# A change to a kernel

A Trainium2 kernel in raw Bass. Each change is traced through the code before it is run; then its result is given, and at the end why.

## The inputs

The reference program's inputs, by name, type and shape:

~~~text
x: float32 [8, 30, 30, 512]
L0_conv_w_q: float32 [512, 512]
L0_conv_b_q: float32 [512]
L0_conv_w_k: float32 [512, 512]
L0_conv_b_k: float32 [512]
L0_conv_w_v: float32 [512, 512]
L0_conv_b_v: float32 [512]
L0_conv_w_o: float32 [512, 512]
L0_conv_b_o: float32 [512]
L0_conv_dist_bias: float32 [60, 8]
L0_conv_dir_bias: float32 [16, 8]
L0_conv_ln1_g: float32 [512]
L0_conv_ln1_b: float32 [512]
L0_conv_w1: float32 [512, 2048]
L0_conv_b1: float32 [2048]
L0_conv_w2: float32 [2048, 512]
L0_conv_b2: float32 [512]
L0_conv_ln2_g: float32 [512]
L0_conv_ln2_b: float32 [512]
~~~

## The kernel

This version passes the check below. Parts that the changes do not touch are left out, as marked.

~~~python
from contextlib import ExitStack
import concourse.bass as bass
from concourse import mybir
F32 = mybir.dt.float32
F32R = mybir.dt.float32r
I32 = mybir.dt.int32
ALU = mybir.AluOpType
ACT = mybir.ActivationFunctionType
P = 128
IMAGES, GRID, D = 8, 30, 512
S = GRID * GRID
NH = 8
DK = D // NH
FF = 2048
KC = D // P
PAIRS = NH // 2
FC = FF // P
LN_EPS = 1e-5
DISTS, DIRS = 60, 16
ROWS = 4
TILE = ROWS * GRID
TILES = -(-GRID // ROWS)
LAST = S - (TILES - 1) * TILE
SPAD = TILES * TILE
HALF = S // 2
SHIFTS = GRID + ROWS * (TILES - 1) + 2
UROWS, UCOLS = SHIFTS + ROWS - 1, 2 * GRID - 1
WINDOW = SHIFTS * GRID
SCALE = DK ** -0.5
def tile_rows(t):
    return TILE if t < TILES - 1 else LAST
def prepare(nc, dram, x_hi, x_lo, wv, v, k_hi1, q_hi2, ident, spread):
    with ExitStack() as ctx:
        def sb(name, shape, dt=F32):
            return ctx.enter_context(nc.sbuf_tensor(name, shape, dt))
        def sem(name):
            return ctx.enter_context(nc.semaphore(name))
        CH = 413
        NCH = UROWS * UCOLS // CH
# ... lines 40 to 44 left out
        u_ps = ctx.enter_context(nc.psum_tensor("u_ps", [P, 4, 512], F32))
# ... lines 46 to 57 left out
        with nc.Block() as block:
            @block.sync
            def _(sp):
                sp.dma_start(table[0:DISTS, :], dram["dist_bias"]).then_inc(table_landed, 16)
                sp.dma_start(table[DISTS:DISTS + DIRS, :], dram["dir_bias"]).then_inc(table_landed, 16)
                sp.dma_start(onehot[:, :], dram["displacement_onehot"]).then_inc(table_landed, 16)
                for i, name in enumerate(("w_q", "w_k")):
                    for k in range(KC):
                        sp.dma_start(qk_split[:, :, i, 1, k].bitcast(F32),
                                     dram[name][k * P:(k + 1) * P, :].rearrange("p (c n) -> p c n", c=PAIRS))\
                          .then_inc(raw_landed[i], 16)
                with sp.Fori(0, KC) as k:
                    sp.dma_start(wv[:, 1, bass.ds(k, 1)].rearrange("p a n -> p (a n)").bitcast(F32),
                                 dram["w_v"][bass.ds(k * P, P), :]).then_inc(raw_landed[2], 16)
                with sp.Fori(0, KC) as k:
                    sp.dma_start(x_lo[:, bass.ds(k, 1)].rearrange("p a n -> p (a n)").bitcast(F32),
                                 dram["x_t"][bass.ds(k * P, P), 0:S]).then_inc(first_x_landed, 16)
                sp.wait_ge(u_copied, NCH)
                for w in range(GRID):
                    sp.dma_start(dram["skew"][:, w].rearrange("h (r c) -> h r c", c=GRID),
                                 u_view[:, :, GRID - 1 - w:2 * GRID - 1 - w]).then_inc(skew_stored, 16)
                sp.wait_ge(skew_stored, 16 * GRID)
            @block.scalar
            def _(act):
                for i in range(2):
                    act.wait_ge(raw_landed[i], 16 * KC)
                    for c in range(PAIRS):
                        nc.scalar.activation(qk_split[:, c, i, 0], qk_split[:, c, i, 1].bitcast(F32),
                                             ACT.Copy).then_inc(w_hi_done, 1)
                act.wait_ge(raw_landed[2], 16 * KC)
                nc.scalar.activation(wv[:, 0], wv[:, 1].bitcast(F32), ACT.Copy).then_inc(w_hi_done, 1)
                act.wait_ge(first_x_landed, 16 * KC)
                for k in range(KC):
                    nc.scalar.activation(x_hi[:, k], x_lo[:, k].bitcast(F32), ACT.Copy).then_inc(x_hi_done, 1)
                act.wait_ge(w_lo_done, 2 * PAIRS)
                act.dma_start(dram["qk_weights"].rearrange("c p n -> p c n"),
                              qk_split[:, :, :, :, :, :].rearrange("p c i s k n -> p c (i s k n)").bitcast(F32)).then_inc(split_stored, 16)
                act.wait_ge(split_stored, 16)
            @block.vector
            def _(dve):
                for j in range(NCH):
                    dve.wait_ge(u_ready, j + 1)
                    nc.vector.tensor_copy(u_sb[:, j * CH:(j + 1) * CH], u_ps[0:NH, j % 4, 0:CH]).then_inc(u_copied, 1)
                n = 0
                for i in range(2):
                    for c in range(PAIRS):
                        n += 1
                        dve.wait_ge(w_hi_done, n)
                        nc.vector.tensor_tensor(qk_split[:, c, i, 1], qk_split[:, c, i, 1].bitcast(F32),
                                                qk_split[:, c, i, 0].bitcast(F32), ALU.subtract).then_inc(w_lo_done, 1)
                dve.wait_ge(w_hi_done, n + 1)
                nc.vector.tensor_tensor(wv[:, 1], wv[:, 1].bitcast(F32), wv[:, 0].bitcast(F32),
                                        ALU.subtract).then_inc(w_lo_done, 1)
                for k in range(KC):
                    dve.wait_ge(x_hi_done, k + 1)
                    nc.vector.tensor_tensor(x_lo[:, k], x_lo[:, k].bitcast(F32), x_hi[:, k].bitcast(F32), ALU.subtract)
            @block.gpsimd
            def _(pool):
                nc.gpsimd.memset(ident[:, :], 0.0).then_inc(constant_step, 1)
                nc.gpsimd.memset(spread[:, :, :], -1.0).then_inc(constant_step, 1)
                pool.wait_ge(constant_step, 2)
                nc.gpsimd.affine_select(out=ident[:, :], in_=ident[:, :], compare_op=ALU.not_equal, fill=1.0,
                                        base=0, pattern=[[-1, TILE]], channel_multiplier=1).then_inc(constant_step, 1)
                flat = spread[:, :, :].rearrange("p a n -> p (a n)")
                nc.gpsimd.affine_select(out=flat, in_=flat, compare_op=ALU.is_ge, fill=0.0, base=0,
                                        pattern=[[1, SPAD]], channel_multiplier=-TILE).then_inc(constant_step, 1)
                pool.wait_ge(constant_step, 4)
                nc.gpsimd.affine_select(out=flat, in_=flat, compare_op=ALU.is_ge, fill=0.0, base=TILE - 1,
                                        pattern=[[-1, SPAD]], channel_multiplier=TILE)
                for t in range(TILES):
                    nc.gpsimd.memset(v[:, t, :, DK:DK + 1], 1.0)
                nc.gpsimd.memset(q_hi2[:, :, S:SPAD].bitcast(F32), 0.0).then_inc(constant_step, 1)
                pool.wait_ge(constant_step, 5)
                nc.gpsimd.memset(k_hi1[DK:DK + TILES, :, :].bitcast(F32), 1.0)
            @block.tensor
            def _(pe):
                pe.wait_ge(table_landed, 48)
                for j in range(NCH):
                    if j >= 4:
                        pe.wait_ge(u_copied, j - 3)
                    nc.tensor.matmul(u_ps[0:NH, j % 4, 0:CH], table[:, :], onehot[:, j * CH:(j + 1) * CH],
                                     start=True, stop=True).then_inc(u_ready, 1)
def attention(nc, dram, images, x_hi, x_lo, wv, v, k_hi1, q_hi2, ident, spread):
    with ExitStack() as ctx:
        def sb(name, shape, dt=F32):
            return ctx.enter_context(nc.sbuf_tensor(name, shape, dt))
        def ps(name):
            return ctx.enter_context(nc.psum_tensor(name, [P, 2, 512], F32))
        def sem(name):
            return ctx.enter_context(nc.semaphore(name))
        STEPS = NH * TILES
        RING = 4
# ... lines 150 to 190 left out
        N = None
        FIRST = [[(N, N, N), (N, 0, N), (1, N, N), (2, N, 3), (4, N, N), (5, N, 6), (7, N, N), (N, N, N)],
                 [(N, N, N), (N, N, N), (N, 0, N), (1, N, N), (2, N, 3), (4, N, 5), (6, N, 7), (N, N, N)]]
        FIRST_V = [[], [], [0, 1], [2, 3], [4, 5], [6, 7], [], []]
        TURN_V = 6
        WEIGHED = [[0, 1, 1, 1, 1, 1, 1, 2], [1, 0, 1, 1, 1, 1, 1, 2]]
        def halves(a):
            return a.rearrange("p (t n) -> p t n", t=2)
        def window(h, rows, top):
            stop = top - S
            return halves(bias[0:rows, h, top:(stop if stop >= 0 else None):-1])
        def projected(h):
            return h // 2 + 1 if h % 2 == 0 and h // 2 + 1 < PAIRS else None
        def each_image(eng, image):
            with eng.Fori(0, images - 1) as b:
                image(b, True)
            image(images - 1, False)
# ... lines 208 to 211 left out
            def _(sp):
                for counted in from_one:
                    sp.sem_inc(counted, 1)
        with nc.Block() as block:
            @block.sync
            def _(sp):
                def load_pair(c):
                    sp.dma_start(w_qk[:, :, :, :, :].rearrange("p i s k n -> p (i s k n)").bitcast(F32),
                                 dram["qk_weights"][c]).then_inc(wqk_landed, 16)
                sp.dma_start(b_qk[:, 0], dram["b_q"]).then_inc(small_landed, 16)
                sp.dma_start(b_qk[:, 1], dram["b_k"]).then_inc(small_landed, 16)
                sp.dma_start(bv[:, :], dram["b_v"].to_broadcast([TILE, D])).then_inc(small_landed, 16)
                load_pair(0)
                for a in range(ROWS):
                    o = (ROWS - 1 - a) * GRID
                    sp.dma_start(bias[a * GRID:(a + 1) * GRID, :, :],
                                 dram["skew"][:, :, o:o + WINDOW].rearrange("h w n -> w h n")).then_inc(bias_landed, 16)
                def image(b, has_next):
                    for c in range(1, PAIRS):
                        sp.wait_ge(qk_ready, b * (2 * PAIRS) + (2 * c + 1))
                        load_pair(c)
                    if has_next:
                        sp.wait_ge(v_ready, b * TILES + (TILES + 1))
                        sp.wait_ge(qk_ready, b * (2 * PAIRS) + (2 * PAIRS + 1))
                        load_pair(0)
                        with sp.Fori(0, KC) as k:
                            sp.dma_start(x_lo[:, bass.ds(k, 1)].rearrange("p a n -> p (a n)").bitcast(F32),
                                         dram["x_t"][bass.ds(k * P, P), bass.ds(b * S + S, S)]).then_inc(x_landed, 16)
                each_image(sp, image)
            @block.gpsimd
            def _(pool):
                def lower_qk(b, h):
                    s, j, r = h % 2, h // 2 % 2, DK * (h % 2)
                    pool.wait_ge(hi_copied, b * NH + (h + 1))
                    nc.gpsimd.tensor_tensor(q_lom[0:DK, s, 0:S], q_f[r:r + DK, j], q_hi2[r:r + DK, s, 0:S].bitcast(F32),
                                            ALU.subtract).then_inc(q_lo_done, 1)
                    pool.wait_ge(q_lo_done, b * NH + (h + 1))
                    nc.gpsimd.tensor_tensor(k_hilo[DK:P, s], k_f[r:r + DK, j], k_hilo[r:r + DK, s].bitcast(F32),
                                            ALU.subtract).then_inc(lo_split, 1)
                    pool.wait_ge(lo_split, b * NH + (h + 2))
                def lower_x(b, k):
                    pool.wait_ge(x_upper_done, b * KC + (k + 1))
                    nc.gpsimd.tensor_tensor(x_lo[:, k], x_lo[:, k].bitcast(F32), x_hi[:, k].bitcast(F32),
                                            ALU.subtract).then_inc(x_split, 1)
                    pool.wait_ge(x_split, b * KC + (k + 2))
                def image(b, has_next):
                    lower_qk(b, 0)
                    for h in range(1, NH):
                        lower_qk(b, h)
                    if has_next:
                        for k in range(KC):
                            lower_x(b, k)
                each_image(pool, image)
            @block.scalar
            def _(act):
                def stage(b, i, c):
                    act.wait_ge(qk_ready, b * (2 * PAIRS) + (2 * c + i + 2))
                    act.wait_ge(lo_split, b * NH + max(2 * c - 1, 1))
                    src = st[0] if c == 0 and i == 1 else s1
                    out = halves(q_f[:, c % 2, S - 1::-1]) if i == 0 else halves(k_f[:, c % 2])
                    nc.scalar.activation(out, src[:, :, 0:HALF], ACT.Identity, bias=b_qk[:, i, c:c + 1],
                                         scale=SCALE if i == 0 else 1.0).then_inc(qk_staged, 1)
                def upper(b, h, part):
                    s, j, r = h % 2, h // 2 % 2, DK * (h % 2)
                    if part == 0:
                        act.wait_ge(qk_staged, b * (2 * PAIRS) + (2 * (h // 2) + 2))
                        act.wait_ge(scores_ready, b * STEPS + (1 + (TILES * (h - 1) if h else 0)))
                        nc.scalar.activation(q_hi2[0:DK, s, 0:S], q_f[r:r + DK, j], ACT.Copy)
                        nc.scalar.activation(k_hilo[0:DK, s], k_f[r:r + DK, j], ACT.Copy).then_inc(head_hi, 1)
                    else:
                        nc.scalar.activation(q_hi2[DK:P, s, 0:S], q_f[r:r + DK, j], ACT.Copy)
                        if r:
                            nc.scalar.activation(k_hilo[DK:P, s], k_f[r:r + DK, j], ACT.Copy)
                        nc.scalar.activation(k_hi1[0:DK, s], k_f[r:r + DK, j], ACT.Copy).then_inc(hi_copied, 1)
                def upper_x(b, k):
                    act.wait_ge(x_landed, b * (KC * 16) + KC * 16)
                    nc.scalar.activation(x_hi[:, k], x_lo[:, k].bitcast(F32), ACT.Copy).then_inc(x_upper_done, 1)
                def exponentials(b, h, t):
                    s = TILES * h + t
                    act.wait_ge(biased, b * STEPS + (s + 2))
                    a = probs[0:tile_rows(t), s % RING]
                    nc.scalar.activation(a, a, ACT.Exp).then_inc(exped, 1)
                def take_context(b, h):
                    act.wait_ge(pv_done, b * STEPS + (TILES * (h + 1) + 1))
                    act.wait_ge(ctx_stored, b * (NH * 32) + (h * 32 + 1))
                    nc.scalar.activation(halves(ctx_sb[:, S - 1::-1]), ct[0:DK + 1, :, 0:HALF], ACT.Copy).then_inc(ctx_copied, 1)
                def store_context(b, h):
                    act.wait_ge(ctx_copied, b * NH + (h + 2))
                    act.dma_start(dram["ctx"][h * DK:(h + 1) * DK, bass.ds(b * S, S)], ctx_sb[0:DK, :]).then_inc(ctx_stored, 16)
                    act.dma_start(dram["sums"][h:h + 1, bass.ds(b * S, S)], ctx_sb[DK:DK + 1, :]).then_inc(ctx_stored, 16)
# ... lines 302 to 304 left out
                def image(b, has_next):
# ... lines 306 to 309 left out
                    for h in range(NH):
                        if h + 1 < NH:
                            upper(b, h + 1, 0)
                        for t in range(TILES):
                            exponentials(b, h, t)
                            if t < 2 and projected(h):
                                stage(b, t, projected(h))
                            if h and t == (0 if projected(h) else 1):
                                take_context(b, h - 1)
                            if t == 2 and h:
                                store_context(b, h - 1)
                            if t == 2 and h + 1 < NH:
                                upper(b, h + 1, 1)
                            if has_next and h == NH - 2 and 3 <= t < 3 + KC:
                                upper_x(b, t - 3)
                    take_context(b, NH - 1)
                    store_context(b, NH - 1)
                each_image(act, image)
                act.wait_ge(ctx_stored, images * NH * 32 + 1)
            @block.vector
            def _(dve):
                def take_v(b, t):
                    dve.wait_ge(v_ready, b * TILES + (t + 2))
                    m = tile_rows(t)
                    nc.vector.tensor_tensor(v[0:m, t, :, 0:DK], st[(t // 2 + 1) % 2][0:m, t % 2, :].rearrange("p (h n) -> p h n", n=DK),
                                            bv[0:m, :].rearrange("p (h n) -> p h n", n=DK), ALU.add).then_inc(v_staged, 1)
                def first_max(b, h, t):
                    top = (SHIFTS - ROWS + 1 - ROWS * t) * GRID + GRID - 1
                    for n in range(2):
                        dve.wait_ge(first_ready, b * (2 * STEPS) + (2 * (TILES * h + t) + n + 1))
                        dve.sem_inc(first_seen, 1)
                        nc.vector.tensor_tensor_reduce(s1[0:TILE, n, 0:HALF], s1[0:TILE, n, 0:HALF], window(h, TILE, top)[:, n],
                                                       1.0, -3e38, ALU.add, ALU.max, half_maxima[:, n, t:t + 1]).then_inc(maxed, 1)
                def join_max(b, h):
                    dve.wait_ge(maxed, b * (2 * STEPS) + 2 * TILES * (h + 1))
                    nc.vector.tensor_tensor(maxima[:, :], half_maxima[:, 0], half_maxima[:, 1], ALU.max).then_inc(max_joined, 1)
                def spread_max(b, h):
                    dve.wait_ge(turned, b * NH + (h + 1))
                    a = s1[0:TILES, 0:1, 0:TILE].to_broadcast([TILES, TILES, TILE])
                    nc.vector.tensor_tensor(q_lom[DK:DK + TILES, h % 2, :].rearrange("p (a n) -> p a n", a=TILES),
                                            a, spread[:, :, :], ALU.mult).then_inc(max_spread, 1)
                def add_bias(b, h, t):
                    s, m = TILES * h + t, tile_rows(t)
                    dve.wait_ge(scores_ready, b * STEPS + (s + 2))
                    if s >= RING:
                        dve.wait_ge(pv_done, b * STEPS + (s - RING + 2))
                    top = ROWS * (TILES - 1 - t) * GRID + S - 1
                    nc.vector.tensor_tensor(halves(probs[0:m, s % RING, :]), st[s % 2][0:m, :, 0:HALF], window(h, m, top),
                                            ALU.add).then_inc(biased, 1)
                dve.wait_ge(small_landed, 48)
                dve.wait_ge(bias_landed, 16 * ROWS)
                def image(b, has_next):
                    dve.wait_ge(pv_done, b * STEPS + 1)
                    for t in range(TILES):
                        for i in FIRST_V[t]:
                            first_max(b, 0, i)
                        if t == TURN_V:
                            spread_max(b, 0)
                        take_v(b, t)
                        if t == TURN_V - 1:
                            join_max(b, 0)
                    for h in range(NH):
                        for t in range(TILES):
                            before, after, between = FIRST[projected(h) is not None][t] if h + 1 < NH else (N, N, N)
                            if t == TILES - 1 and h + 1 < NH:
                                spread_max(b, h + 1)
                            if before is not N:
                                first_max(b, h + 1, before)
                            add_bias(b, h, t)
                            for i in (after, between):
                                if i is not N:
                                    first_max(b, h + 1, i)
                            if t == TILES - 2 and h + 1 < NH:
                                join_max(b, h + 1)
                each_image(dve, image)
            @block.tensor
            def _(pe):
                def project(b, i, c):
# ... lines 388 to 398 left out
                    for k in range(KC):
                        for w, xs in ((0, x_hi), (0, x_lo), (1, x_hi)):
                            for n in range(2):
                                mm = nc.tensor.matmul(out[:, n, 0:HALF], w_qk[:, i, w, k, :],
                                                      xs[:, k, n * HALF:(n + 1) * HALF],
                                                      start=(k == 0 and w == 0 and xs is x_hi),
                                                      stop=(k == KC - 1 and w == 1))
                    mm.then_inc(qk_ready, 1)
                def project_v(b, t, between):
# ... lines 408 to 414 left out
                    for k in range(KC):
                        for xs, w in ((x_hi, 0), (x_hi, 1), (x_lo, 0)):
                            mm = nc.tensor.matmul(st[(t // 2 + 1) % 2][0:m, t % 2, :], xs[:, k, t * TILE:t * TILE + m], wv[:, w, k],
                                                  start=(k == 0 and xs is x_hi and w == 0),
                                                  stop=(k == KC - 1 and xs is x_lo))
                        if k == KC // 2 - 1 and between:
                            first_scores(b, 0, between[0])
                    mm.then_inc(v_ready, 1)
# ... lines 423 to 437 left out
                def turn_max(b, h):
                    pe.wait_ge(max_joined, b * NH + (h + 1))
                    nc.tensor.matmul(s1[0:TILES, 0, 0:TILE], maxima[:, :], ident[:, :], start=True, stop=True)\
                      .then_inc(turned, 1)
# ... lines 442 to 459 left out
                def weigh_values(b, h, t, h_next=None, between=None):
                    m, i = tile_rows(t), TILES * h + t
                    pe.wait_ge(exped, b * STEPS + (i + 1))
                    if t == 0:
                        pe.wait_ge(ctx_copied, b * NH + (h + 1))
                    for n in range(2):
                        mm = nc.tensor.matmul(ct[0:DK + 1, n, 0:HALF], v[0:m, t, h], probs[0:m, i % RING, n * HALF:(n + 1) * HALF],
                                              start=(t == 0), stop=(t == TILES - 1))
                        if n == 0 and between is not N:
                            first_scores(b, h_next, between)
                    mm.then_inc(pv_done, 1)
                def image(b, has_next):
# ... lines 472 to 477 left out
                    for h in range(NH):
                        for t in range(TILES):
                            before, after, between = FIRST[projected(h) is not None][t] if h + 1 < NH else (N, N, N)
                            if t == TILES - 1 and h + 1 < NH:
                                turn_max(b, h + 1)
                            if before is not N:
                                first_scores(b, h + 1, before)
                            scores(b, h, t)
                            late.append((h, t))
                            if t == 0 and projected(h):
                                project(b, 0, projected(h))
                            if after is not N:
                                first_scores(b, h + 1, after)
                            for u in range(WEIGHED[projected(h) is not None][t] if late[1:] else 0):
                                weigh_values(b, *late.pop(0), h + 1, between if not u else N)
                            if t == 1 and projected(h):
                                project(b, 1, projected(h))
                    if has_next:
# ... lines 496 to 500 left out
TOKENS = IMAGES * S
SUB = 120
SUBS = 3
TT = SUB * SUBS
NT = TOKENS // TT
NEWTON = 3
RSQRT_MAGIC = 0x5F3759DF
def feed_forward(nc, dram):
    with ExitStack() as ctx:
        def sb(name, shape, dt=F32):
            return ctx.enter_context(nc.sbuf_tensor(name, shape, dt))
        def ps(name, shape):
            return ctx.enter_context(nc.psum_tensor(name, shape, F32))
        def sem(name):
            return ctx.enter_context(nc.semaphore(name))
        wo = [sb(f"wo_{p}", [P, KC, D], F32R) for p in ("hi", "lo")]
        w1 = [sb(f"w1_{p}", [P, KC, FF], F32R) for p in ("hi", "lo")]
        w2 = [sb(f"w2_{p}", [P, FC, D], F32R) for p in ("hi", "lo")]
        bo_row, g1_row, be1_row, g2_row, be2_row = (sb(n, [SUB, D]) for n in ("bo_row", "g1_row", "be1_row", "g2_row", "be2_row"))
        b1_col = sb("b1_col", [P, FC])
        g1_col = sb("g1_col", [P, KC])
# ... lines 522 to 525 left out
        z_ps = ps("z_ps", [P, SUBS, 512])
        weights = [("w_o", wo, 0, KC), ("w1", w1, 0, KC // 2), ("w1", w1, KC // 2, KC)]
        weights += [("w2", w2, f, f + KC) for f in range(0, FC, KC)]
        weights_landed = [sem(f"weights_landed{n}") for n in range(len(weights))]
        weights_hi = sem("weights_hi")
        weights_lo = sem("weights_lo")
# ... lines 532 to 540 left out
        c_inv = sb("c_inv", [P, 2, TT])
        res = sb("res", [SUB, 2, SUBS, D])
        parts_t = [[sb(f"parts_{p}_{e}", [P, KC, TT], F32R) for p in ("hi", "lo")] for e in range(2)]
        g = sb("g", [P, 2, TT])
# ... lines 545 to 555 left out
        x_landed = [sem("x_landed_even"), sem("x_landed_odd")]
        x_biased = sem("x_biased")
        z_ready = sem("z_ready")
        z_taken = sem("z_taken")
        ln_step = sem("ln_step")
        ln_passed = sem("ln_passed")
        normed1 = sem("normed1")
        normed2 = sem("normed2")
        turned = sem("turned2")
        turn_staged = sem("turn_staged")
        a_hi = sem("a_hi")
        a_split = sem("a_split")
        h_ready = sem("h_ready")
        g_done = sem("g_done")
        h_hi = sem("h_hi")
        h_split = sem("h_split")
        y_step = sem("y_step")
        y_taken = sem("y_taken")
        scaled = sem("scaled")
        residual_ready = sem("residual_ready")
        out_ready = sem("out_ready")
        out_stored = [sem("out_stored_even"), sem("out_stored_odd")]
        LN_OPS = SUBS * 2 + 3 + 3 * NEWTON
        CONTEXT_AT, OUT_AT, NORM_AT, TURN_AT = 2, 6, 8, 13
        TURNED = [[]] * TURN_AT + [[0, 1, 2], [3]] + [[]] * (FC - TURN_AT - 2)
        TAKEN = [[]] * TURN_AT + [[0, 1], [2, 3]] + [[]] * (FC - TURN_AT - 2)
        def tiles(eng, front, body, tail):
            front(0, 0, 0)
            body(0, 0, 0, False, True)
            with eng.Fori(0, (NT - 2) // 2) as u:
                body(u * 2 + 1, u, 1, True, True)
                body(u * 2 + 2, u + 1, 0, True, True)
            body(NT - 1, (NT - 1) // 2, 1, True, False)
            tail(NT - 1, 1)
        def nothing(*_):
            return None
        with nc.Block() as block:
            @block.sync
            def _(sp):
                def load_context(t, c):
                    if c == 0:
                        sp.wait_ge(a_split, t * KC)
                    sp.wait_ge(ctx_split, t * KC + (c - 1 if c >= 2 else 0))
                    sp.sem_inc(sp_passed, 1)
                    sp.dma_start(c_raw[:, c % 2], dram["ctx"][c * P:(c + 1) * P, bass.ds(t * TT, TT)])\
                      .then_inc(ctx_landed[c % 2], 16)
                    for i in range(2):
                        sp.dma_start(c_inv[i * DK:(i + 1) * DK, c % 2],
                                     dram["inverse"][2 * c + i:2 * c + i + 1, bass.ds(t * TT, TT)].to_broadcast([DK, TT]))\
                          .then_inc(ctx_landed[c % 2], 16)
                def load_x(t, u, e):
                    sp.wait_ge(out_stored[e], u * 16)
                    sp.dma_start(res[:, e], dram["x"][bass.ds(t * TT, TT), :].rearrange("(s p) n -> p s n", p=SUB))\
                      .then_inc(x_landed[e], 16)
                def load_weights(n):
                    name, to, begin, end = weights[n]
                    with sp.Fori(begin, end) as k:
                        sp.dma_start(to[1][:, bass.ds(k, 1)].rearrange("p a n -> p (a n)").bitcast(F32),
                                     dram[name][bass.ds(k * P, P), :]).then_inc(weights_landed[n], 16)
                def front(t, u, e):
                    sp.dma_start(sums[:, :], dram["sums"].rearrange("h (a n) -> (h a) n", a=P // NH)).then_inc(sums_landed, 16)
                    load_weights(0)
                    for row, name in ((bo_row, "b_o"), (g1_row, "ln1_g"), (be1_row, "ln1_b"), (g2_row, "ln2_g"),
                                      (be2_row, "ln2_b"), (b2_row, "b2")):
                        sp.dma_start(row[:, :], dram[name].to_broadcast([SUB, D])).then_inc(rows_landed, 16)
                    for col, name in ((b1_col, "b1"), (g1_col, "ln1_g_col"), (be1_col, "ln1_b_col")):
                        sp.dma_start(col[:, :], dram[name]).then_inc(rows_landed, 16)
                    load_x(t, u, e)
                    sp.wait_ge(inverted, 1)
                    sp.dma_start(dram["inverse"].rearrange("h (a n) -> (h a) n", a=P // NH), sums[:, :])\
                      .then_inc(inverse_stored, 16)
                    load_weights(1)
                    sp.wait_ge(inverse_stored, 16)
                    load_context(t, 0)
                    load_context(t, 1)
                    load_weights(2)
                    load_context(t, 2)
                    load_context(t, 3)
                    for n in range(3, len(weights)):
                        load_weights(n)
                def store(t, e):
                    sp.wait_ge(out_ready, t + 1)
                    sp.dma_start(dram["out"][bass.ds(t * TT, TT), :].rearrange("(s p) n -> p s n", p=SUB), res[:, e])\
                      .then_inc(out_stored[e], 16)
                def body(t, u, e, has_prev, has_next):
                    if has_next:
                        for c in range(KC):
                            load_context(t + 1, c)
                    if has_prev:
                        store(t - 1, 1 - e)
                    if has_next:
                        load_x(t + 1, u + e, 1 - e)
                tiles(sp, front, body, store)
                sp.wait_ge(out_stored[0], NT // 2 * 16)
                sp.wait_ge(out_stored[1], NT // 2 * 16)
            @block.gpsimd
            def _(pool):
                def divide_context(t, e):
                    for c in range(KC):
                        pool.wait_ge(ctx_landed[c % 2], (t * 2 + (c // 2 + 1)) * 48)
                        nc.gpsimd.tensor_tensor(c_raw[:, c % 2], c_raw[:, c % 2], c_inv[:, c % 2], ALU.mult).then_inc(divided, 1)
                        pool.wait_ge(ctx_hi, t * KC + (c + 1))
                        nc.gpsimd.tensor_tensor(parts_t[e][1][:, c], c_raw[:, c % 2], parts_t[e][0][:, c].bitcast(F32),
                                                ALU.subtract).then_inc(ctx_split, 1)
                def bias_x(u, e):
                    pool.wait_ge(x_landed[e], (u + 1) * 16)
                    for s in range(SUBS):
                        nc.gpsimd.tensor_tensor(res[:, e, s], res[:, e, s], bo_row[:, :], ALU.add).then_inc(x_biased, 1)
                def scale_and_shift(n, e, g_row, b_row, done):
                    for s in range(SUBS):
                        nc.gpsimd.tensor_tensor(res[:, e, s], res[:, e, s], g_row[:, :], ALU.mult).then_inc(scaled, 1)
                    pool.wait_ge(scaled, n * SUBS + SUBS)
                    for s in range(SUBS):
                        i = nc.gpsimd.tensor_tensor(res[:, e, s], res[:, e, s], b_row[:, :], ALU.add)
                    i.then_inc(done, 1)
                def body(t, u, e, has_prev, has_next):
                    if has_next:
                        divide_context(t + 1, 1 - e)
                    if has_prev:
                        pool.wait_ge(normed2, t * SUBS)
                        scale_and_shift(t * 2, 1 - e, g2_row, be2_row, out_ready)
                    if has_next:
                        bias_x(u + e, 1 - e)
                        pool.wait_ge(turned, t * KC + 2 * KC)
                        scale_and_shift(t * 2 + 1, 1 - e, g1_row, be1_row, residual_ready)
                def first(t, u, e):
                    nc.gpsimd.memset(ident[:, :], 0.0).then_inc(ident_set, 1)
                    pool.wait_ge(ident_set, 1)
                    nc.gpsimd.affine_select(out=ident[:, :], in_=ident[:, :], compare_op=ALU.not_equal, fill=1.0,
                                            base=0, pattern=[[-1, SUB]], channel_multiplier=1).then_inc(ident_set, 1)
                    pool.wait_ge(rows_landed, 16 * 9)
                    nc.gpsimd.tensor_tensor(be1_row[:, :], be1_row[:, :], b2_row[:, :], ALU.add).then_inc(rows_added, 1)
                    divide_context(t, e)
                    bias_x(u, e)
                    pool.wait_ge(rows_added, 1)
                    pool.wait_ge(turned, KC)
                    scale_and_shift(0, e, g1_row, be1_row, residual_ready)
                def tail(t, e):
                    pool.wait_ge(normed2, NT * SUBS)
                    scale_and_shift(2 * NT - 1, e, g2_row, be2_row, out_ready)
                tiles(pool, first, body, tail)
            @block.scalar
            def _(act):
                def weights_upper(n):
                    _, to, begin, end = weights[n]
                    act.wait_ge(weights_landed[n], (end - begin) * 16)
                    nc.scalar.activation(to[0][:, begin:end], to[1][:, begin:end].bitcast(F32), ACT.Copy).then_inc(weights_hi, 1)
                def context_upper(t, e, c):
                    act.wait_ge(divided, t * KC + (c + 1))
                    nc.scalar.activation(parts_t[e][0][:, c], c_raw[:, c % 2], ACT.Copy).then_inc(ctx_hi, 1)
                def take_turned(t, e, c):
                    act.wait_ge(turned, t * KC + (c + 1))
                    if c < 2:
                        act.wait_ge(ctx_split, t * KC + KC)
                    else:
                        act.wait_ge(a_split, t * KC + (c - 1))
                    nc.scalar.activation(c_raw[:, c % 2], z_ps[:, c % SUBS, 0:TT], ACT.Identity, bias=be1_col[:, c:c + 1],
                                         scale=g1_col[:, c:c + 1]).then_inc(turn_staged, 1)
                    act.wait_ge(turn_staged, t * KC + (c + 1))
                    nc.scalar.activation(parts_t[e][0][:, c], c_raw[:, c % 2], ACT.Copy).then_inc(a_hi, 1)
                def gelu(t, f):
                    act.wait_ge(h_ready, t * FC + (f + 1))
                    act.wait_ge(h_split, t * FC + (f - 1 if f >= 2 else 0))
                    nc.scalar.activation(g[:, f % 2], h_ps[:, f % 2, 0:TT], ACT.Gelu, bias=b1_col[:, f:f + 1])\
                      .then_inc(g_done, 1)
                    act.wait_ge(y_step, t * FC + (f - 1 if f >= 2 else 0))
                    act.wait_ge(g_done, t * FC + (f + 1))
                    nc.scalar.activation(h_t[0][:, f % 2], g[:, f % 2], ACT.Copy).then_inc(h_hi, 1)
                def front(t, u, e):
                    for n in range(2):
                        weights_upper(n)
                    context_upper(t, e, 0)
                    context_upper(t, e, 1)
                    weights_upper(2)
                    context_upper(t, e, 2)
                    context_upper(t, e, 3)
                    for n in range(3, len(weights)):
                        weights_upper(n)
                    act.wait_ge(rows_landed, 16 * 9)
                    for c in range(KC):
                        take_turned(t, e, c)
                def body(t, u, e, has_prev, has_next):
                    for f in range(FC):
                        gelu(t, f)
                        if CONTEXT_AT <= f < CONTEXT_AT + KC and has_next:
                            context_upper(t + 1, 1 - e, f - CONTEXT_AT)
                        for c in TAKEN[f] if has_next else ():
                            take_turned(t + 1, 1 - e, c)
                tiles(act, front, body, nothing)
            @block.vector
            def _(dve):
                def then(i, q, n):
                    i.then_inc(ln_step, 1)
                    dve.wait_ge(ln_step, q * LN_OPS + n)
                def moments(q, e, s):
                    then(nc.vector.bn_stats(stats[:, :], res[:, e, s]), q, 2 * s + 1)
                    dve.sem_inc(ln_passed, 1)
                    then(nc.vector.bn_aggr(mean_var[:, s, :], stats[:, :]), q, 2 * s + 2)
                def inverse_roots(q):
                    n = 2 * SUBS
                    bits = root[:, :].bitcast(I32)
                    then(nc.vector.tensor_scalar(var[:, :], mean_var[:, :, 1], LN_EPS, None, ALU.add), q, n + 1)
                    then(nc.vector.tensor_scalar(bits, var[:, :].bitcast(I32), 1, None, ALU.logical_shift_right), q, n + 2)
                    then(nc.vector.tensor_scalar(bits, bits, -1.0, float(RSQRT_MAGIC), ALU.mult, ALU.add), q, n + 3)
                    n += 3
                    for _ in range(NEWTON):
                        then(nc.vector.tensor_tensor(step[:, :], root[:, :], root[:, :], ALU.mult), q, n + 1)
                        then(nc.vector.scalar_tensor_tensor(out=step[:, :], in0=step[:, :], scalar=-0.5, in1=var[:, :],
                                                            op0=ALU.mult, op1=ALU.mult), q, n + 2)
                        then(nc.vector.scalar_tensor_tensor(out=root[:, :], in0=step[:, :], scalar=1.5, in1=root[:, :],
                                                            op0=ALU.add, op1=ALU.mult), q, n + 3)
                        n += 3
                def normalise(e, done):
                    for s in range(SUBS):
                        nc.vector.tensor_scalar(res[:, e, s], res[:, e, s], mean_var[:, s, 0:1], root[:, s:s + 1],
                                                ALU.subtract, ALU.mult).then_inc(done, 1)
                def take_z(t, e, s):
                    dve.wait_ge(x_biased, t * SUBS + (s + 1))
                    dve.wait_ge(z_ready, t * SUBS + (s + 1))
                    nc.vector.tensor_tensor(res[:, e, s], z_ps[0:SUB, s, :], res[:, e, s], ALU.add).then_inc(z_taken, 1)
                    dve.wait_ge(z_taken, t * SUBS + (s + 1))
                def a_lower(t, e, c):
                    dve.wait_ge(a_hi, t * KC + (c + 1))
                    nc.vector.tensor_tensor(parts_t[e][1][:, c], c_raw[:, c % 2], parts_t[e][0][:, c].bitcast(F32),
                                            ALU.subtract).then_inc(a_split, 1)
                def h_lower(t, f):
                    dve.wait_ge(h_hi, t * FC + (f + 1))
                    nc.vector.tensor_tensor(h_t[1][:, f % 2], g[:, f % 2], h_t[0][:, f % 2].bitcast(F32),
                                            ALU.subtract).then_inc(h_split, 1)
                def take_y(t, e):
                    dve.wait_ge(residual_ready, t + 1)
                    dve.wait_ge(y_step, t * FC + FC)
                    for s in range(SUBS):
                        nc.vector.tensor_tensor(res[:, e, s], y_ps[0:SUB, s, :], res[:, e, s], ALU.add).then_inc(y_taken, 1)
                def weights_lower(n):
                    dve.wait_ge(weights_hi, n + 1)
                    _, to, begin, end = weights[n]
                    nc.vector.tensor_tensor(to[1][:, begin:end], to[1][:, begin:end].bitcast(F32),
                                            to[0][:, begin:end].bitcast(F32), ALU.subtract).then_inc(weights_lo, 1)
                def front(t, u, e):
                    dve.wait_ge(sums_landed, 16)
                    nc.vector.reciprocal(sums[:, :], sums[:, :]).then_inc(inverted, 1)
                    for n in range(3):
                        weights_lower(n)
                    for s in range(SUBS):
                        take_z(0, 0, s)
                        moments(0, 0, s)
                        if s < 2:
                            weights_lower(3 + s)
                    inverse_roots(0)
                    normalise(0, normed1)
                    for c in range(KC):
                        a_lower(0, 0, c)
                def body(t, u, e, has_prev, has_next):
                    for f in range(FC):
                        h_lower(t, f)
                        if not has_prev and f in (1, 3):
                            weights_lower(5 + f // 2)
                        if has_prev:
                            if f == 0:
                                dve.wait_ge(y_taken, t * SUBS)
                            if f < SUBS:
                                moments(t * 2, 1 - e, f)
                            if f == SUBS:
                                inverse_roots(t * 2)
                                normalise(1 - e, normed2)
                        if has_next:
                            if NORM_AT <= f < NORM_AT + SUBS:
                                take_z(t + 1, 1 - e, f - NORM_AT)
                                moments(t * 2 + 1, 1 - e, f - NORM_AT)
                            if f == NORM_AT + SUBS:
                                inverse_roots(t * 2 + 1)
                                normalise(1 - e, normed1)
                            for c in TAKEN[f]:
                                a_lower(t + 1, 1 - e, c)
                    take_y(t, e)
                def tail(t, e):
                    dve.wait_ge(y_taken, NT * SUBS)
                    for s in range(SUBS):
                        moments(NT * 2 - 1, e, s)
                    inverse_roots(NT * 2 - 1)
                    normalise(e, normed2)
                tiles(dve, front, body, tail)
            @block.tensor
            def _(pe):
                PASSES = ((0, 0), (0, 1), (1, 0))
                def project_out(t, e, s):
                    if s == 0:
                        pe.wait_ge(ctx_split, t * KC + KC)
                        pe.wait_ge(turn_staged, t * KC)
                    for k in range(KC):
                        for x, w in PASSES:
                            mm = nc.tensor.matmul(z_ps[0:SUB, s, :], parts_t[e][x][:, k, s * SUB:(s + 1) * SUB], wo[w][:, k, :],
                                                  start=(k + x + w == 0), stop=(k == KC - 1 and x == 1))
                    mm.then_inc(z_ready, 1)
                def turn(t, e, c):
                    if c == 0:
                        pe.wait_ge(normed1, t * SUBS + SUBS)
                    if c >= SUBS:
                        pe.wait_ge(turn_staged, t * KC + (c - SUBS + 1))
                    for s in range(SUBS):
                        mm = nc.tensor.transpose(z_ps[:, c % SUBS, s * SUB:(s + 1) * SUB], res[:, e, s, c * P:(c + 1) * P],
                                                 ident[:, :])
                    mm.then_inc(turned, 1)
                def widen(t, e, f):
                    if f == 0:
                        pe.wait_ge(a_split, t * KC + KC)
                    pe.wait_ge(g_done, t * FC + (f - 1 if f >= 2 else 0))
                    for k in range(KC):
                        for x, w in ((0, 0), (1, 0), (0, 1)):
                            mm = nc.tensor.matmul(h_ps[:, f % 2, 0:TT], w1[w][:, k, f * P:(f + 1) * P], parts_t[e][x][:, k, :],
                                                  start=(k + x + w == 0), stop=(k == KC - 1 and w == 1))
                    mm.then_inc(h_ready, 1)
                def narrow(t, f, first_tile):
                    pe.wait_ge(h_split, t * FC + (f + 1))
                    if first_tile and f % KC == 0:
                        pe.wait_ge(weights_lo, 4 + f // KC)
                    if f == 0:
                        pe.wait_ge(y_taken, t * SUBS)
                    for s in range(SUBS):
                        for x, w in PASSES:
                            mm = nc.tensor.matmul(y_ps[0:SUB, s, :], h_t[x][:, f % 2, s * SUB:(s + 1) * SUB], w2[w][:, f, :],
                                                  start=(f + x + w == 0), stop=(f == FC - 1 and x == 1))
                    mm.then_inc(y_step, 1)
                def front(t, u, e):
                    pe.wait_ge(weights_lo, 1)
                    for s in range(SUBS):
                        project_out(0, 0, s)
                    pe.wait_ge(ident_set, 2)
                    for c in range(KC):
                        turn(0, 0, c)
                def body(t, u, e, has_prev, has_next):
                    for f in range(FC):
                        if not has_prev and f == 0:
                            pe.wait_ge(weights_lo, 3)
                        widen(t, e, f)
                        for c in TURNED[f] if has_next else ():
                            turn(t + 1, 1 - e, c)
                        if f:
                            narrow(t, f - 1, not has_prev)
                        if OUT_AT <= f < OUT_AT + SUBS and has_next:
                            project_out(t + 1, 1 - e, f - OUT_AT)
                    narrow(t, FC - 1, not has_prev)
                tiles(pe, front, body, nothing)
def build(nc, dram, images=IMAGES):
    with ExitStack() as ctx:
        def sb(name, shape, dt=F32):
            return ctx.enter_context(nc.sbuf_tensor(name, shape, dt))
# ... lines 904 to 916 left out
def displacement_onehot():
    import numpy as np
    r, c = np.indices((UROWS, UCOLS))
    dh = (GRID + 1 - r).astype(np.float64)
    dw = (GRID - 1 - c).astype(np.float64)
    dist = np.minimum(np.sqrt(dh ** 2 + dw ** 2).astype(np.int64), DISTS - 1)
    direction = ((np.arctan2(dh, dw) + np.pi) / (2.0 * np.pi) * DIRS).astype(np.int64) % DIRS
    direction = np.where((dh == 0) & (dw == 0), 0, direction)
    out = np.zeros((DISTS + DIRS, r.size), np.float32)
    out[dist.ravel(), np.arange(r.size)] = 1.0
    out[DISTS + direction.ravel(), np.arange(r.size)] = 1.0
    return out
def kernel(**inputs):
# ... lines 930 to 932 left out
    def given(name):
        return np.ascontiguousarray(inputs[name if name == "x" else "L0_conv_" + name])
    def columns(name):
        return np.ascontiguousarray(given(name).reshape(-1, P).T)
# ... lines 937 to 947 left out
    dram = {name: nc.dram_tensor(name, a.shape, mybir.dt.from_np(a.dtype), kind="ExternalInput").ap()
            for name, a in arrays.items()}
    for name, shape in (("skew", (NH, GRID, UROWS * GRID)), ("qk_weights", (PAIRS, P, 4 * KC * P)),
                        ("ctx", (D, TOKENS)), ("sums", (NH, TOKENS)), ("inverse", (NH, TOKENS))):
        dram[name] = nc.dram_tensor(name, shape, F32, kind="Internal").ap()
    dram["out"] = nc.dram_tensor("out", (TOKENS, D), F32, kind="ExternalOutput").ap()
# ... lines 954 to 957 left out
~~~

## The check

Each version is built for the chip and then run in the instruction-level simulator with its race detector on. The run must end, and the outputs must be finite and agree with the reference within bounds. A version can fail by a data race, a semaphore race, a deadlock, NaN or inf, wrong values, a read of memory that it has not written, or a refusal by the build. The simulator fills memory that was never written with NaN and refuses most reads of bytes that still belong to an earlier tile.

## Change 1, to the kernel above

~~~diff
--- before.py
+++ after.py
@@ -587,6 +587,13 @@
                 body(u * 2 + 2, u + 1, 0, True, True)
             body(NT - 1, (NT - 1) // 2, 1, True, False)
             tail(NT - 1, 1)
+        def scale_and_shift(eng, ops, n, e, g_row, b_row, done):
+            for s in range(SUBS):
+                ops.tensor_tensor(res[:, e, s], res[:, e, s], g_row[:, :], ALU.mult).then_inc(scaled, 1)
+            eng.wait_ge(scaled, n * SUBS + SUBS)
+            for s in range(SUBS):
+                i = ops.tensor_tensor(res[:, e, s], res[:, e, s], b_row[:, :], ALU.add)
+            i.then_inc(done, 1)
         def nothing(*_):
             return None
         with nc.Block() as block:
@@ -624,14 +631,13 @@
                     sp.wait_ge(inverted, 1)
                     sp.dma_start(dram["inverse"].rearrange("h (a n) -> (h a) n", a=P // NH), sums[:, :])\
                       .then_inc(inverse_stored, 16)
-                    load_weights(1)
                     sp.wait_ge(inverse_stored, 16)
                     load_context(t, 0)
                     load_context(t, 1)
-                    load_weights(2)
+                    load_weights(1)
                     load_context(t, 2)
                     load_context(t, 3)
-                    for n in range(3, len(weights)):
+                    for n in range(2, len(weights)):
                         load_weights(n)
                 def store(t, e):
                     sp.wait_ge(out_ready, t + 1)
@@ -661,23 +667,16 @@
                     pool.wait_ge(x_landed[e], (u + 1) * 16)
                     for s in range(SUBS):
                         nc.gpsimd.tensor_tensor(res[:, e, s], res[:, e, s], bo_row[:, :], ALU.add).then_inc(x_biased, 1)
-                def scale_and_shift(n, e, g_row, b_row, done):
-                    for s in range(SUBS):
-                        nc.gpsimd.tensor_tensor(res[:, e, s], res[:, e, s], g_row[:, :], ALU.mult).then_inc(scaled, 1)
-                    pool.wait_ge(scaled, n * SUBS + SUBS)
-                    for s in range(SUBS):
-                        i = nc.gpsimd.tensor_tensor(res[:, e, s], res[:, e, s], b_row[:, :], ALU.add)
-                    i.then_inc(done, 1)
                 def body(t, u, e, has_prev, has_next):
                     if has_next:
                         divide_context(t + 1, 1 - e)
                     if has_prev:
                         pool.wait_ge(normed2, t * SUBS)
-                        scale_and_shift(t * 2, 1 - e, g2_row, be2_row, out_ready)
+                        scale_and_shift(pool, nc.gpsimd, t * 2, 1 - e, g2_row, be2_row, out_ready)
                     if has_next:
                         bias_x(u + e, 1 - e)
                         pool.wait_ge(turned, t * KC + 2 * KC)
-                        scale_and_shift(t * 2 + 1, 1 - e, g1_row, be1_row, residual_ready)
+                        scale_and_shift(pool, nc.gpsimd, t * 2 + 1, 1 - e, g1_row, be1_row, residual_ready)
                 def first(t, u, e):
                     nc.gpsimd.memset(ident[:, :], 0.0).then_inc(ident_set, 1)
                     pool.wait_ge(ident_set, 1)
@@ -689,11 +688,8 @@
                     bias_x(u, e)
                     pool.wait_ge(rows_added, 1)
                     pool.wait_ge(turned, KC)
-                    scale_and_shift(0, e, g1_row, be1_row, residual_ready)
-                def tail(t, e):
-                    pool.wait_ge(normed2, NT * SUBS)
-                    scale_and_shift(2 * NT - 1, e, g2_row, be2_row, out_ready)
-                tiles(pool, first, body, tail)
+                    scale_and_shift(pool, nc.gpsimd, 0, e, g1_row, be1_row, residual_ready)
+                tiles(pool, first, body, nothing)
             @block.scalar
             def _(act):
                 def weights_upper(n):
@@ -722,14 +718,10 @@
                     act.wait_ge(g_done, t * FC + (f + 1))
                     nc.scalar.activation(h_t[0][:, f % 2], g[:, f % 2], ACT.Copy).then_inc(h_hi, 1)
                 def front(t, u, e):
-                    for n in range(2):
-                        weights_upper(n)
-                    context_upper(t, e, 0)
-                    context_upper(t, e, 1)
-                    weights_upper(2)
-                    context_upper(t, e, 2)
-                    context_upper(t, e, 3)
-                    for n in range(3, len(weights)):
+                    weights_upper(0)
+                    for c in range(KC):
+                        context_upper(t, e, c)
+                    for n in range(1, len(weights)):
                         weights_upper(n)
                     act.wait_ge(rows_landed, 16 * 9)
                     for c in range(KC):
@@ -795,22 +787,22 @@
                 def front(t, u, e):
                     dve.wait_ge(sums_landed, 16)
                     nc.vector.reciprocal(sums[:, :], sums[:, :]).then_inc(inverted, 1)
-                    for n in range(3):
+                    for n in range(2):
                         weights_lower(n)
                     for s in range(SUBS):
                         take_z(0, 0, s)
                         moments(0, 0, s)
-                        if s < 2:
-                            weights_lower(3 + s)
                     inverse_roots(0)
                     normalise(0, normed1)
+                    for n in range(2, 4):
+                        weights_lower(n)
                     for c in range(KC):
                         a_lower(0, 0, c)
                 def body(t, u, e, has_prev, has_next):
                     for f in range(FC):
                         h_lower(t, f)
-                        if not has_prev and f in (1, 3):
-                            weights_lower(5 + f // 2)
+                        if not has_prev and f in (1, 3, 5):
+                            weights_lower(4 + f // 2)
                         if has_prev:
                             if f == 0:
                                 dve.wait_ge(y_taken, t * SUBS)
@@ -835,6 +827,9 @@
                         moments(NT * 2 - 1, e, s)
                     inverse_roots(NT * 2 - 1)
                     normalise(e, normed2)
+                    dve.wait_ge(scaled, (NT * 2 - 1) * SUBS)
+                    dve.wait_ge(normed2, NT * SUBS)
+                    scale_and_shift(dve, nc.vector, NT * 2 - 1, e, g2_row, be2_row, out_ready)
                 tiles(dve, front, body, tail)
             @block.tensor
             def _(pe):
~~~

### Trace

1. Hunks in order.
 - Hunk 1: `scale_and_shift` becomes a shared helper taking `eng, ops`. It touches `res`, a gain row, a shift row, semaphore `scaled` and the semaphore `done`.
 - Hunk 2 (SP front): `load_weights(1)` moves after contexts 0 and 1, and `load_weights(2)` moves after context 3. Touches `weights_landed[1..2]` and `ctx_landed`.
 - Hunks 3 and 4 (Pool): the calls go through the helper. The Pool `tail` is removed, with its wait `normed2 >= NT * SUBS`.
 - Hunk 5 (ACT front): the order becomes weights 0, four `context_upper`, then weights 1 to 6. Touches `weights_hi`, `ctx_hi`.
 - Hunk 6 (DVE front and body): weights 0,1 come before `take_z`, 2,3 after `normalise`, and 4,5,6 at f = 1,3,5.
 - Hunk 7 (DVE tail): two waits, then `scale_and_shift(dve, nc.vector, NT * 2 - 1, ...)` on `res[:, 1]`, `g2_row`, `be2_row`, with increments of `scaled` and `out_ready`.

2. Hunk 2: can SP stall for ever? `weights` has 7 entries: w_o, two halves of w1, four quarters of w2. SP waits for `inverted` (the first DVE compute), then `inverse_stored`. `load_context(0, 2)` waits `ctx_split >= 1` and `load_context(0, 3)` waits `>= 2`. Split 1 needs Pool's divide of c=0 and ACT's `context_upper(0)`. ACT needs only `weights_landed[0]` beforehand, and that load is issued at the very start. Weights 1 now stand between contexts 1 and 2, and nothing in contexts 0 and 1 needs them. All seven groups are still loaded: 0, 1, then `range(2, len(weights))`. No cycle.

3. Hunk 5: ACT and the front chain. ACT does `context_upper` 0..3, each waiting `divided >= c+1`. For c=2 Pool needs `ctx_landed[0] >= 96`, loaded by SP after `ctx_split >= 1`, which Pool gives after `ctx_hi >= 1`. The chain moves forward. `weights_upper(1..6)` waits only on the landing of each group. `weights_hi` reaches n+1 after group n in the same order as DVE's `dve.wait_ge(weights_hi, n + 1)`, so each count names the right group.

4. Hunk 6: counts of `weights_lo`. The front gives 1, 2, then after `normalise` 3, 4. In the body `4 + f // 2` gives 4 at f=1, 5 at f=3, 6 at f=5, so the total is 7 and no group is repeated. PE waits: `weights_lo >= 1` in the front, `>= 3` before `widen(0,0)`, and `narrow(f)` at f=0,4,8,12 waits 4,5,6,7. Does DVE depend on a PE step that is itself waiting? `h_lower(0,1)` needs `widen(0,1)`, which precedes `narrow(0,0)` on PE. `narrow(0,0)` needs 4, met in the front. `narrow(0,4)` needs 5, given after `h_lower(0,1)`. `narrow(0,8)` needs 6, after f=3. `narrow(0,12)` needs 7, after f=5. All come earlier than the need.

5. Does moving groups 2 and 3 after `normalise` block the turn? PE's `turn(0,0,0)` waits `normed1 >= 3`, already incremented. `turn(0,0,3)` waits `turn_staged >= 1`, from ACT after `weights_upper(6)`. DVE in `weights_lower(3)` waits `weights_hi >= 4`, which ACT passes before its `take_turned`. ACT's `take_turned(c=2)` waits `a_split >= 1`, from DVE after group 3. No loop closes. Between `moments` of s and the next `take_z`, removing the weight work leaves neighbours ordered by `then`, which waits for `bn_aggr` before `stats` is rewritten.

6. Hunks 3, 4: how many `scaled` increments come from Pool? NT = 7200/360 = 20. Calls: n=0 in `first`, n=1 in body t=0; for t=1..18, n=2t and 2t+1; for t=19, n=38. That is 39 calls, 117 increments. Call 38 waits `scaled >= 117` between its multiplies and its adds.

7. Hunk 7, data. DVE waits `scaled >= (NT * 2 - 1) * SUBS` = 117, so every Pool multiply has finished. Its own three raise it to 120, and `eng.wait_ge(scaled, 39 * 3 + 3)` needs 120. Pool's wait for 117 cannot be met by a DVE increment, because DVE adds none before 117. `normed2 >= 60` covers DVE's own `normalise(1, normed2)`, the same-engine read-after-write that the Trainium skill's VectorE page says needs a semaphore. `res[:, 1]` was last written by Pool in call 37, whose `residual_ready` 20 `take_y(19, 1)` awaited. `g2_row` and `be2_row` landed before Pool passed `rows_landed >= 144`, and DVE follows Pool through `scaled`. Operands are SBUF fp32 with equal start partitions, so they are legal on VectorE. The bytes of tile 19 are ordered.

8. Hunk 7, `out_ready`: who increments it now? Pool increments it on the last add of calls 2, 4, ..., 38, giving 1 to 19. DVE increments it once more on its last add. SP waits `out_ready >= t + 1`: for `store(18, 0)` in body t=19 that is `>= 19`, and for `store(19, 1)` it is `>= 20`. Is DVE's increment ordered after Pool's nineteenth? DVE waited for `scaled >= 117`, which is reached by the multiplies of call 38. The adds of call 38 come after that: `i = ops.tensor_tensor(res[:, e, s], res[:, e, s], b_row[:, :], ALU.add)` and then `i.then_inc(done, 1)`. So 117 says nothing about the adds or the nineteenth increment.

9. Does another wait supply that order? In body t=19 DVE has `has_next` False, so no `take_z` follows whose `x_biased` would pass through Pool after call 38. `take_y(19)` waits `residual_ready >= 20`, from call 37, before call 38 in Pool's program. `y_taken`, `h_hi` and `y_step` come from DVE, ACT and PE; none of those engines waits for `out_ready` or for Pool after call 38. `normed2` is DVE's own. DVE waits on no `out_stored`. So nothing orders the two.

10. Consequence: `out_ready` may stand at 18 when DVE's last add increments it to 19. SP's wait `>= 19` is then met by DVE while Pool is still adding `be2_row` into `res[:, 0]`, and the store of tile 18 reads it. By likely timing, call 38 starts after DVE's f=3 normalise and ends long before the tail, so the values would normally be right. The semaphore nevertheless has two unordered incrementers under one wait. In the version before, all 20 increments came from Pool in program order, so the removed Pool tail carried this order implicitly.

11. Weighing. The omitted lines do not bear on `out_ready`; the printed feed-forward blocks show all its uses. Weight reordering, counts, operands and deadlock all close. The one fault is the wait at 19, which Pool's nineteenth or DVE's only increment can meet. The related data race on `res[:, 0]` follows only through that wait, so a semaphore race is the report expected first. The forecast is failure by a semaphore race near the end of the feed-forward.

Verdict before the run: it fails with a semaphore race (chance of passing: 10 in 100).

### Result

The version failed with a semaphore race.

~~~text
SemaphoreRace: DVE (I-7705) increments semaphore 181:out_ready from 19 to 20 and is not ordered after SP (I-5974)'s wait for it >= 19, which can be met by Pool (I-6213) (incremented it to 19) and also by this update: on hardware the wait may pass after either.
~~~

## Trying a fix

Step 8 found this fault: Pool (I-6213) makes `out_ready` 19 on the last add of call 38, SP (I-5974) waits for 19, and DVE (I-7705) adds the twentieth after only `scaled >= 117`. The repair here orders DVE's increment after Pool's nineteenth; no other semaphore has this gap.

~~~diff
--- before.py
+++ after.py
@@ -829,4 +829,5 @@
                     normalise(e, normed2)
                     dve.wait_ge(scaled, (NT * 2 - 1) * SUBS)
+                    dve.wait_ge(out_ready, NT - 1)
                     dve.wait_ge(normed2, NT * SUBS)
                     scale_and_shift(dve, nc.vector, NT * 2 - 1, e, g2_row, be2_row, out_ready)
~~~

The new wait needs 19, which only Pool's increments can supply, so DVE's increment follows every one that SP's wait for 19 counted. No cycle arises: call 38 needs `normed2 >= 57`, which DVE gives at f=3 of the last body, and its own `scaled >= 117`. The added risk is small: a second fault may have been hidden, such as in the store of `res[:, 1]`, whose last DVE add alone carries the increment. Chance of passing: 93 in 100.

The patched version passed the check.

The pass bears out the missing order: with `dve.wait_ge(out_ready, NT - 1)` the patch cures the fault and keeps the change, though it was not run on a chip. It gives up the overlap of DVE's tail multiplies with Pool's adds of call 38. "After only `scaled >= 117`" is too narrow: `dve.wait_ge(normed2, NT * SUBS)` and the helper's wait for 120 also precede the increment, but neither covers those adds.

## Why change 1 failed

The message gives the rule: an increment that a wait does not count must not be able to meet that wait in place of one that it counts. Such an increment is safe when it is ordered after the wait, or after the increments that the wait counted. In the original kernel Pool's own tail made the twentieth increment in program order.

A chip could be harmed: the Trainium skill's overview says that engines run in parallel and synchronise only through semaphores, so a slow Pool could let SP store tile 18 from `res[:, 0]` before `be2_row` is added. Timing makes that unlikely.

The trace in hindsight. The forecast was right. Step 8 decided it, and step 9 closed the other routes; both hold. The counts of steps 4 and 6 to 8 recheck from the printed code.

The data race on `res[:, 0]` in steps 10 and 11 was not reported. It needs SP's wait for 19 to be met by DVE, and in the patched version DVE increments only after Pool's nineteenth.

The patched version keeps the weight order of steps 2 to 5, the shared helper and the DVE tail, and its pass agrees with those steps. None of these parts was run alone. No deciding step rested on left-out lines.

To carry over. When a piece of one engine's work moves to another engine, look at its increment of a shared semaphore. For each wait that does not count that increment, check that the increment is ordered after the wait, or after the increments that the wait counts. A wait on an intermediate semaphore, such as the multiplies' `scaled`, does not cover the increment that follows it.
